# A change to a kernel

A Trainium2 kernel in raw Bass. Each change is traced through the code before it is run; then its result is given, and at the end why.

## The inputs

From the reference program:

~~~python
kernel_name = 'mk_prb_d2_jaxref_r8_c255a3'
~~~

The reference program's inputs, by name, type and shape:

~~~text
L0_attn_hidden_states: float32 [2, 1024, 256]
L0_attn_Wq: float32 [256, 256]
L0_attn_Wk: float32 [256, 256]
L0_attn_Wv: float32 [256, 256]
L0_attn_Wo: float32 [256, 256]
L0_attn_bank_weights: float32 [16, 4]
L0_attn_memories: float32 [4, 16, 16, 16]
L0_attn_memory_norms: float32 [4, 16, 16]
L0_ffn_w_gating: float32 [2, 256, 1024]
L0_ffn_w_linear: float32 [1024, 256]
L1_attn_wq: float32 [256, 3072]
L1_attn_wkv_a: float32 [256, 128]
L1_attn_wkv_b: float32 [64, 4096]
L1_attn_wo: float32 [2048, 256]
L1_attn_kv_norm_w: float32 [64]
L1_ffn_W_router: float32 [256, 8]
L1_ffn_W_gate: float32 [256, 688]
L1_ffn_W_up: float32 [256, 688]
L1_ffn_W_down: float32 [688, 256]
L1_ffn_sA_gate: float32 [256, 8]
L1_ffn_sB_gate: float32 [8, 688]
L1_ffn_sA_up: float32 [256, 8]
L1_ffn_sB_up: float32 [8, 688]
L1_ffn_sA_down: float32 [688, 8]
L1_ffn_sB_down: float32 [8, 256]
L1_ffn_A_gate: float32 [8, 256, 8]
L1_ffn_B_gate: float32 [8, 8, 688]
L1_ffn_A_up: float32 [8, 256, 8]
L1_ffn_B_up: float32 [8, 8, 688]
L1_ffn_A_down: float32 [8, 688, 8]
L1_ffn_B_down: float32 [8, 8, 256]
L1_ffn_expert_bias: float32 [8]
~~~

## The kernel

This version passes the check below. Parts that the changes do not touch are left out, as marked.

~~~python
import concourse.bass as bass
from concourse import mybir
from contextlib import ExitStack
B, T, D = 2, 1024, 256
H0, D0, NB = 16, 16, 4
HID = 1024
H, NOPE, ROPE, VD, KVR = 16, 128, 64, 128, 64
E, RANK, DFF = 8, 8, 688
CH = 512
NC = T // CH
TPC = CH // 128
# ... lines 12 to 17 stand in the diff
RING = 4
LAG = 3
ROWS_SLOT = (1, 5)
GELU_C, GELU_S = 0.044677734375, 0.796875
# ... lines 22 to 27 left out
def fused_two_layers(nc, x_in, const_in, wq0_in, wo0_in, mem_in, mnorm_in, mrow_in, bw_in, bwself_in,
# ... lines 29 to 33 left out
    with ctx:
        def sb(name, shape, dt=fp32):
            return ctx.enter_context(nc.sbuf_tensor(name, shape, dt))
        def sem(name):
            return ctx.enter_context(nc.semaphore(name))
        xg = sb("xg", [128, NC, TPC, D])
# ... lines 40 to 49 left out
        wq0 = sb("wq0", [128, KD, D])
        wo0 = sb("wo0", [128, KD, D])
# ... lines 52 to 59 left out
        wl8 = sb("wl8", [128, HID // 128, D], fp8)
        WQH = sb("WQH", [128, KD, H, 128], bf16)
        WQL = sb("WQL", [128, KD, H, 128], bf16)
        GH = sb("GH", [128, H // 2, D], bf16)
        GL = sb("GL", [128, H // 2, D], bf16)
        KVH = sb("KVH", [128, KD, 128], bf16)
# ... lines 66 to 81 stand in the diff
        LAT = sb("LAT", [128, T // 128, 130], bf16)
        XH = sb("XH", [128, KD, CH], bf16)
        XL = sb("XL", [128, KD, CH], bf16)
        nhalf = sb("nhalf", [128, TPC])
# ... lines 86 to 96 left out
        class Cut:
            def __init__(self):
                self.at = 0
            def take(self, words, dt=fp32):
                a = arena[:, self.at:self.at + words]
                self.at += words
                assert self.at <= ARENA, self.at
                return a if dt == fp32 else a.bitcast(dt)
        cut = Cut()
        r_wg = cut.take(KD * 2 * HID).rearrange("p (k g d) -> p k g d", k=KD, g=2)
        r_wl = cut.take(8 * D).rearrange("p (k d) -> p k d", k=8)
# ... lines 108 to 110 left out
        r_wo = cut.take(H * D).rearrange("p (h d) -> p h d", h=H)
        r_kva = cut.take(KD * 128).rearrange("p (k d) -> p k d", k=KD)
        r_gu = cut.take(KD * 2 * DFF).rearrange("p (k g d) -> p k g d", k=KD, g=2)
        r_wd = cut.take(NM * D).rearrange("p (m d) -> p m d", m=NM)
        r_lora = cut.take(DFF + D)
        r_bgu = cut.take(DFF)
        r_ad = cut.take(NM * 64).rearrange("p (m d) -> p m d", m=NM)
        r_bd = cut.take(D)
        r_wqT = cut.take(H * D).rearrange("p (h d) -> p h d", h=H)
        cut = Cut()
        QTH = cut.take(H * CH // 2, bf16).rearrange("p (h n) -> p h n", h=H)
        QTL = cut.take(H * CH // 2, bf16).rearrange("p (h n) -> p h n", h=H)
# ... lines 123 to 125 left out
        PH = cut.take(6 * CH // 2, bf16).rearrange("p (b n) -> p b n", b=6)
        PL = cut.take(6 * CH // 2, bf16).rearrange("p (b n) -> p b n", b=6)
        cv = cut.take(TPC * 66).rearrange("p (t c) -> p t c", t=TPC)
        ctok = cut.take(TPC * 128).rearrange("p (t c) -> p t c", t=TPC)
        cut = Cut()
        cut.at = H * CH
        ex = cut.take(KD * CH).rearrange("p (k n) -> p k n", k=KD)
        sig = cut.take(KD * CH).rearrange("p (k n) -> p k n", k=KD)
        sn = cut.take(4 * CH).rearrange("p (b n) -> p b n", b=4)
        rnorm = cut.take(CH // 2)
        rsplit = cut.take(CH // 2, bf16)
        gcp = cut.take(4 * CH, bf16).rearrange("p (b g n) -> p b g n", b=4, g=2)
        ucp = cut.take(4 * CH, bf16).rearrange("p (b g n) -> p b g n", b=4, g=2)
        inner = cut.take(2 * CH, bf16).rearrange("p (b g n) -> p b g n", b=2, g=2)
        tanhg = cut.take(2 * CH, bf16).rearrange("p (b g n) -> p b g n", b=2, g=2)
        act8 = cut.take(8 * CH // 4, fp8).rearrange("p (k n) -> p k n", k=8)
        combT = cut.take(KD * CH).rearrange("p (k n) -> p k n", k=KD)
        fb = cut.take(TPC * D // 2, bf16).rearrange("p (t d) -> p t d", t=TPC)
        xq8 = cut.take(KD * CH // 4, fp8).rearrange("p (k n) -> p k n", k=KD)
        l0_low = cut.at
        xn = cut.take(TPC * D).rearrange("p (t d) -> p t d", t=TPC)
        xnT = cut.take(KD * CH).rearrange("p (k n) -> p k n", k=KD)
        cut = Cut()
        th = cut.take(TPC * E).rearrange("p (t e) -> p t e", t=TPC)
        bi = cut.take(TPC * E).rearrange("p (t e) -> p t e", t=TPC)
        cmp1 = cut.take(TPC * 64).rearrange("p (t e f) -> p t e f", t=TPC, e=E)
        cmp2 = cut.take(TPC * 64).rearrange("p (t e f) -> p t e f", t=TPC, e=E)
        rank = cut.take(TPC * E).rearrange("p (t e) -> p t e", t=TPC)
# ... lines 154 to 161 stand in the diff
        kr1 = cut.take(TPC * 64).rearrange("p (t c) -> p t c", t=TPC)
        kr2 = cut.take(TPC * 64).rearrange("p (t c) -> p t c", t=TPC)
        kss = cut.take(TPC)
        knr = cut.take(TPC)
        tt = cut.take(2 * CH).rearrange("p (b n) -> p b n", b=2)
        a1 = cut.take(2 * CH).rearrange("p (b n) -> p b n", b=2)
        hf = cut.take(2 * CH).rearrange("p (b n) -> p b n", b=2)
# ... lines 169 to 176 stand in the diff
            return ps[:, bank + t // 2, (t % 2) * 256:(t % 2) * 256 + D]
        def token_major_all(bank):
            return ps[:, bank:bank + 2, :].rearrange("p b (t d) -> p (b t) d", t=2)
        loads = ["const", "small", "l0", "wg", "wl", "wq", "wqr", "wv", "kva", "gu", "wd", "tail"]
        ld = {n: sem("loaded_" + n) for n in loads}
        x_loaded = [sem(f"x_loaded{c}") for c in range(NC)]
        sums_ready = sem("sums_ready")
        prep_mm = sem("prep_mm")
        prep_hi = sem("prep_hi")
        prep_lo = sem("prep_lo")
        prep_dve = sem("prep_dve")
# ... lines 188 to 193 stand in the diff
        gu_ready gate_copied up_copied sq_ready inner_ready tanh_ready act8_ready norm_ready r_ready rbc_ready sn_ready comb_done
        combT_ready y0_ready y1_ready y1_added fb_ready ra_ready th_ready kvc_ready kvs_ready kss_ready knr_ready ktok_ready
        kT_ready kth_ready ktl_ready xaw_ready xawT_ready zh_ready zl_ready m_ready tt_ready hf_ready hh_ready hs_ready
        z_ready zw_ready z2T_ready z2h_ready z2l_ready y2_ready
# ... lines 198 to 201 left out
        S = {n: sem(n) for n in names}
        stored = sem("stored")
# ... lines 204 to 208 left out
        def unit_columns(c, u):
            return slice(min(at for _, _, at in UNITS[c][u]), CH)
        def unit_number(b, c, h, u):
            return (b * 11 + c * 3) * H + h * len(UNITS[c]) + u
        def score_bank(c, u):
            return 2 + u % RING if c else (2, 4, 5)[u]
        def weight_buffer(c, par, u):
            return u % RING if c else 3 * par + u
# ... lines 217 to 222 stand in the diff
            return i // TPC, i % TPC
        def first_unit(i, units):
            return [i - 7] if 0 <= i - 7 < units else []
        def row(c):
            return slice(c * CH, (c + 1) * CH)
        @block.sync
        def _(sp):
            def load(dst, src, name):
                sp.dma_start(dst, src).then_inc(ld[name], 16)
# ... lines 232 to 242 left out
            load(r_bgu, bgu_in, "tail")
            load(r_ad[0:FM[-1][1], NM - 1, :], ad_in[(NM - 1) * 128:DFF, :], "tail")
            load(r_gu.rearrange("p k g n -> p k (g n)"), wgu_in.rearrange("(k p) g n -> p k (g n)", p=128), "gu")
            load(r_wd[:, 0:NM - 1, :], wd_in[0:(NM - 1) * 128, :].rearrange("(m p) n -> p m n", p=128), "wd")
# ... lines 247 to 254 left out
                    if b + 1 < B:
                        sp.wait_ge(stored, 16 * (b * NC + c + 1))
                        sp.dma_start(xg[:, c], x_rows(b + 1, c)).then_inc(x_loaded[c], 16)
            sp.wait_ge(stored, 16 * B * NC)
# ... lines 259 to 264 stand in the diff
                    ts = slice(2 * g, 2 * g + 2)
                    pool.wait_ge(S["var_ready"], (n * 2 + l) * 2 + g + 1)
                    nc.gpsimd.tensor_tensor(rstd[:, ts], ve[:, ts], nhalf[:, ts], ALU.pow) \
                        .then_inc(S["rstd_ready"], 1)
# ... lines 269 to 325 left out
        BANKS = [("g", i) for i in range(H // 4)] + [("wq", i) for i in range(4)] \
            + [("gu", i) for i in range(4)] + [("wd", i) for i in range(NM // 2)]
# ... lines 328 to 331 left out
        def _(act):
            def load(dst, src, name):
                act.dma_start(dst, src).then_inc(ld[name], 16)
# ... lines 335 to 341 left out
            load(r_ad[:, 0:NM - 1, :], ad_in[0:(NM - 1) * 128, :].rearrange("(m p) n -> p m n", p=128), "tail")
            load(r_bd[0:64, :], bd_in, "tail")
            load(r_lora[0:72, :], lora_in, "gu")
            load(r_wd[0:FM[-1][1], NM - 1, :], wd_in[(NM - 1) * 128:DFF, :], "wd")
# ... lines 346 to 348 left out
            for i, (kind, j) in enumerate(BANKS):
# ... lines 350 to 359 left out
                if kind == "wq":
                    act.wait_ge(prep_mm, i + 1)
                    k, hh = j // 2, j % 2
                    nc.scalar.activation(WQH[:, k, 8 * hh:8 * hh + 8, 0:64],
                                         src.rearrange("p (h d) -> p h d", h=8), ACT.Copy, scale=SCALE) \
                        .then_inc(prep_hi, 1)
                elif kind == "g":
                    act.wait_ge(prep_mm, i + 1)
                    nc.scalar.copy(GH[:, 2 * j:2 * j + 2, :], src.rearrange("p (h d) -> p h d", h=2)) \
                        .then_inc(prep_hi, 1)
# ... lines 370 to 376 stand in the diff
                        nc.scalar.copy(WDH[:, 2 * j:2 * j + 2, :], r_wd[:, 2 * j:2 * j + 2, :]).then_inc(prep_hi, 1)
                    else:
                        w = FM[-1][1]
                        nc.scalar.copy(WDH[:, 2 * j, :], r_wd[:, 2 * j, :])
                        nc.scalar.copy(WDH[0:w, 2 * j + 1, :], r_wd[0:w, 2 * j + 1, :]).then_inc(prep_hi, 1)
            def layer0(n):
                act.wait_ge(S["xT_ready"], 2 * n + 1)
                nc.scalar.copy(xnT, ps[:, 6:8, :]).then_inc(S["xnT_ready"], 1)
# ... lines 385 to 387 left out
                def copies(q):
                    i = n * 4 + q
                    act.wait_ge(S["gu_ready"], i + 1)
                    nc.scalar.copy(gcp[:, q], ps[:, 2:4, :]).then_inc(S["gate_copied"], 1)
                    nc.scalar.copy(ucp[:, q], ps[:, 4:6, :]).then_inc(S["up_copied"], 1)
# ... lines 393 to 408 left out
                nc.scalar.copy(combT, ps[:, 6:8, :]).then_inc(S["combT_ready"], 1)
# ... lines 410 to 412 left out
                for g in range(2):
                    act.wait_ge(S["y0_ready"], 2 * n + g + 1)
                    nc.scalar.copy(fb[:, 2 * g:2 * g + 2], ps[:, 6 + g, :].rearrange("p (t d) -> p t d", t=2)) \
                        .then_inc(S["fb_ready"], 1)
            def layer1(n):
                b, c = n // NC, n % NC
                act.wait_ge(S["xT_ready"], 2 * n + 2)
                nc.scalar.copy(xnT, ps[:, 6:8, :]).then_inc(S["xnT_ready"], 1)
                act.wait_ge(S["ra_ready"], n + 1)
                nc.scalar.activation(th, token_major_all(0)[:, :, 0:E], ACT.Tanh, scale=0.5) \
                    .then_inc(S["th_ready"], 1)
# ... lines 424 to 430 stand in the diff
                    if m >= 2:
                        act.wait_ge(S["hf_ready"], i - 1)
                    nc.scalar.activation(tt[0:w, m % 2], ps[0:w, 2 + 2 * (m % 2), :], ACT.Tanh, scale=0.5) \
                        .then_inc(S["tt_ready"], 1)
                def hidden_high(m):
                    w = FM[m][1]
                    act.wait_ge(S["hf_ready"], n * NM + m + 1)
                    nc.scalar.copy(HH[0:w, m], hf[0:w, m % 2]).then_inc(S["hh_ready"], 1)
# ... lines 439 to 441 left out
                nc.scalar.copy(KTH[:, row(c)], ps[:, 7, :]).then_inc(S["kth_ready"], 1)
                hidden_high(0)
                hidden_high(1)
                for m in range(2, NM):
# ... lines 446 to 452 stand in the diff
                    if i >= 4:
                        act.wait_ge(S["qt_ready"], u - 3)
                    nc.scalar.copy(qtok[:, i % 4], ps[:, i % 2, :].rearrange("p (h c) -> p h c", h=4)) \
                        .then_inc(S["qn_ready"], 1)
                def q_high(i):
                    u, (q, t) = n * 16 + i, query_step(i)
                    act.wait_ge(S["qt_ready"], u + 1)
                    nc.scalar.copy(QTH[:, 4 * q:4 * q + 4, t * 128:t * 128 + 128],
# ... lines 461 to 480 left out
                def copy_context(h, par):
# ... lines 482 to 484 left out
                    nc.scalar.copy(cv[:, :, 0:65], context_bank(par)[:, :, 0:65]).then_inc(S["cv_ready"], 1)
                def context_high(pair):
                    act.wait_ge(S["ct_ready"], n * (H // 2) + pair + 1)
                    nc.scalar.copy(QTH[:, pair, :] if isinstance(pair, int) else
# ... lines 489 to 519 left out
        def _(dve):
            v = nc.vector
            count = [0]
            def own(ins):
                count[0] += 1
                ins.then_inc(prep_dve, 1)
                dve.wait_ge(prep_dve, count[0])
            k_link = [0]
            def linked(ins):
                k_link[0] += 1
                ins.then_inc(link, 1)
                dve.wait_ge(link, k_link[0])
            def row_stats(n, l, before=None):
                c = n % NC
                halves = [range(2 * g, 2 * g + 2) for g in range(2)]
                for g, ts in enumerate(halves):
                    if before:
                        before(g)
                    for t in ts:
                        ins = v.bn_stats(stats[:, t, :], xg[:, c, t, :])
                    if g:
                        linked(ins)
                for ts in halves:
                    for t in ts:
                        ins = v.bn_aggr(mv[:, t, :], stats[:, t, :])
                linked(ins)
                for g in range(2):
                    s = slice(2 * g, 2 * g + 2)
                    v.tensor_scalar(ve[:, s], mv[:, s, 1], LN_EPS, None, ALU.add).then_inc(S["var_ready"], 1)
            def normalise_rows(n, l):
                i, c = 2 * n + l, n % NC
                for g in range(2):
                    dve.wait_ge(S["rstd_ready"], 2 * i + g + 1)
                    for t in (2 * g, 2 * g + 1):
                        ins = v.tensor_scalar(xn[:, t, :], xg[:, c, t, :], mv[:, t, 0:1], rstd[:, t:t + 1],
                                              ALU.subtract, ALU.mult)
                    ins.then_inc(S["xn_ready"], 1)
            def add_adapter(i):
                kind, j = BANKS[i]
                dve.wait_ge(prep_mm, i + 1)
                if kind == "gu":
                    k, g = j // 2, j % 2
                    two = ps[:, bank_of(i):bank_of(i) + 2, :].rearrange("p b n -> p (b n)")[:, 0:DFF]
                    ins = v.scalar_tensor_tensor(r_gu[:, k, g, :], two, 1.0 / RANK, r_gu[:, k, g, :],
                                                 ALU.mult, ALU.add)
                else:
                    for a in range(2):
                        m = 2 * j + a
                        w = FM[m][1]
                        ins = v.scalar_tensor_tensor(r_wd[0:w, m, :], ps[0:w, bank_of(i), a * D:a * D + D],
                                                     1.0 / RANK, r_wd[0:w, m, :], ALU.mult, ALU.add)
                ins.then_inc(prep_sum, 1)
            for i, (kind, j) in enumerate(BANKS):
                src = ps[:, bank_of(i)]
                if i == H // 4:
                    dve.wait_ge(ld["small"], 48)
                    own(v.tensor_reduce(bsm[:, 0:1], bw[:, :], AX.X, ALU.max, negate=True))
                    own(v.tensor_reduce(bsm[:, 1:2], mrow[:, :], AX.X, ALU.add))
                    dve.wait_ge(prep_act, 2)
                    own(v.tensor_reduce(bsm[:, 2:3], bsm[:, 4:8], AX.X, ALU.add))
                    own(v.reciprocal(bsm[:, 3:4], bsm[:, 2:3]))
                    own(v.tensor_tensor(bsm[:, 9:10], bsm[:, 8:9], bsm[:, 3:4], ALU.mult))
# ... lines 582 to 590 left out
                    own(v.tensor_scalar(bankw[0:64, :], ps[0:64, 7, 0:1], MEM_EPS, bsm[:, 9:10], ALU.is_ge, ALU.mult))
                    v.tensor_copy(bankw[64:128, :], bankw[0:64, :])
                if i == H // 4 + 2:
                    dve.wait_ge(prep_act, 4)
                    for k in range(KD):
                        v.scalar_tensor_tensor(WQL[:, k, :, 64:128], r_wqr[:, k], SCALE, WQH[:, k, :, 64:128],
                                               ALU.mult, ALU.subtract)
                if i == H // 4 + 4:
                    dve.wait_ge(ld["kva"], 64)
# ... lines 600 to 614 stand in the diff
                    add_adapter(i + 1)
                if kind == "wq":
                    k, hh = j // 2, j % 2
                    dve.wait_ge(prep_hi, i + 1)
                    v.scalar_tensor_tensor(WQL[:, k, 8 * hh:8 * hh + 8, 0:64],
                                           src.rearrange("p (h d) -> p h d", h=8), SCALE,
                                           WQH[:, k, 8 * hh:8 * hh + 8, 0:64], ALU.mult, ALU.subtract) \
                        .then_inc(prep_lo, 1)
                elif kind == "g":
                    dve.wait_ge(prep_hi, i + 1)
                    v.tensor_tensor(GL[:, 2 * j:2 * j + 2, :], src.rearrange("p (h d) -> p h d", h=2),
                                    GH[:, 2 * j:2 * j + 2, :], ALU.subtract).then_inc(prep_lo, 1)
# ... lines 627 to 633 stand in the diff
                    for m in (2 * j, 2 * j + 1):
                        w = FM[m][1]
                        ins = v.tensor_tensor(WDL[0:w, m, :], r_wd[0:w, m, :], WDH[0:w, m, :], ALU.subtract)
                    ins.then_inc(prep_lo, 1)
            v.memset(stats[:, :, :], 0.0).then_inc(prep_done, 1)
            dve.wait_ge(prep_done, 1)
            def add_output(n, t):
                dve.wait_ge(S["o_ready"], n * TPC + t + 1)
                v.tensor_tensor(xg[:, n % NC, t], xg[:, n % NC, t], ps[:, output_bank(n, t), 0:D],
                                ALU.add) \
                    .then_inc(S["out_added"], 1)
            def layer0(n, prev):
# ... lines 646 to 658 left out
                for g in range(KD):
                    dve.wait_ge(S["e_ready"], KD * n + g + 1)
                    linked(v.tensor_scalar(ex[:, g], ex[:, g], 1.0, None, ALU.min))
                    ins = v.scalar_tensor_tensor(sig[:, g], ps[:, 6 + g, :], 1.0, ex[:, g], ALU.add, ALU.max)
                ins.then_inc(S["sig_ready"], 1)
# ... lines 664 to 670 left out
                def gelu_outer(*qs):
                    def step_of(ins):
                        k_link[0] += 1
                        ins.then_inc(link, 1)
# ... lines 675 to 697 left out
                linked(v.tensor_scalar(rnorm, ps[:, 6, 0:CH // 2], MEM_EPS, None, ALU.max))
                linked(v.reciprocal(rnorm, rnorm))
                linked(v.tensor_scalar(rnorm, rnorm, bankw[:, :], None, ALU.mult))
                for r in range(2):
                    ins = v.tensor_copy(rsplit[0:64, r * CH // 2:(r + 1) * CH // 2], rnorm[64 * r:64 * r + 64, :])
                linked(ins)
                for r in range(2):
                    tok = slice(r * CH // 2, (r + 1) * CH // 2)
                    ins = v.tensor_tensor(rsplit[64:128, tok], rnorm[64 * r:64 * r + 64, :], rsplit[0:64, tok],
                                          ALU.subtract)
                ins.then_inc(S["r_ready"], 1)
# ... lines 709 to 723 left out
                def add_feed_forward(g):
                    dve.wait_ge(S["fb_ready"], 2 * n + g + 1)
                    ts = slice(2 * g, 2 * g + 2)
# ... lines 727 to 730 left out
            def layer1(n):
                b, c = n // NC, n % NC
                dve.wait_ge(S["xnT_ready"], 2 * n + 2)
                linked(v.tensor_copy(XH[:, :, :], xnT))
                v.tensor_tensor(XL[:, :, :], xnT, XH[:, :, :], ALU.subtract) \
# ... lines 736 to 740 left out
                other = bi.unsqueeze(2).broadcast_to([128, TPC, E, E])
                v.tensor_tensor(cmp1, other, mine, ALU.is_gt)
                linked(v.tensor_tensor(cmp2, other, mine, ALU.is_equal))
# ... lines 744 to 753 left out
                for g in range(2):
                    a = token_major_all(0)[:, :, E + 64 * g:E + 64 * g + 64]
                    ins = v.tensor_tensor(xaw[:, :, 64 * g:64 * g + 64].rearrange("p t (e r) -> p t e r", e=E),
                                          a.rearrange("p t (e r) -> p t e r", e=E), by_rank, ALU.mult)
                ins.then_inc(S["xaw_ready"], 1)
                dve.wait_ge(S["kvs_ready"], n + 1)
                linked(v.tensor_tensor(ksq, kvs[:, :, 0:64], kvs[:, :, 0:64], ALU.mult))
                linked(v.tensor_reduce(kss, ksq, AX.X, ALU.add))
                v.tensor_scalar(kss, kss, 1.0 / KVR, RMS_EPS, ALU.mult, ALU.add).then_inc(S["kss_ready"], 1)
                cs, sn_t = cos[:, TPC * c:TPC * c + TPC, :], sin[:, TPC * c:TPC * c + TPC, :]
                v.tensor_tensor(kr1, kvs[:, :, 64:128], cs, ALU.mult)
# ... lines 765 to 772 stand in the diff
                v.tensor_tensor(ktok[:, :, 0:64], ktok[:, :, 0:64],
                                kvw[:, :].unsqueeze(1).broadcast_to([128, TPC, 64]), ALU.mult) \
                    .then_inc(S["ktok_ready"], 1)
                dve.wait_ge(S["ktok_ready"], n + 1)
                def hidden(m):
                    i, p, w = n * NM + m, m % 2, FM[m][1]
# ... lines 779 to 785 stand in the diff
                    dve.wait_ge(S["hh_ready"], n * NM + m + 1)
                    v.tensor_tensor(HL[0:w, m], hf[0:w, m % 2], HH[0:w, m], ALU.subtract) \
                        .then_inc(S["hs_ready"], 1)
                hidden(0)
# ... lines 790 to 792 left out
                linked(v.tensor_tensor(lat[:, :, 65:129], ktok[:, :, 0:64], lat[:, :, 0:64], ALU.subtract))
                dve.wait_ge(S["kth_ready"], n + 1)
                v.tensor_tensor(KTL[:, row(c)], ps[:, 7, :], KTH[:, row(c)], ALU.subtract) \
# ... lines 796 to 798 left out
                for m in range(2, NM):
                    hidden(m)
                    hidden_low(m)
                dve.wait_ge(S["z_ready"], n + 1)
                v.tensor_tensor(zw.rearrange("p t (e r) -> p t e r", e=E),
# ... lines 804 to 810 stand in the diff
                def rope_sin(i):
                    u, (q, t) = n * 16 + i, query_step(i)
                    src, p = qtok[:, i % 4], i % 2
                    sa = sin[:, TPC * c + t, 0:32].unsqueeze(1).broadcast_to([128, 4, 32])
# ... lines 815 to 827 left out
                def q_low(i):
                    u, (q, t) = n * 16 + i, query_step(i)
                    dve.wait_ge(S["qth_ready"], u + 1)
                    v.tensor_tensor(QTL[:, 4 * q:4 * q + 4, t * 128:t * 128 + 128],
                                    ps[:, 2 + i % 2, :].rearrange("p (h c) -> p h c", h=4),
                                    QTH[:, 4 * q:4 * q + 4, t * 128:t * 128 + 128], ALU.subtract) \
# ... lines 834 to 850 left out
                def p_low(h, par, u):
                    p, cols = weight_buffer(c, par, u), unit_columns(c, u)
                    dve.wait_ge(S["ph_ready"], unit_number(b, c, h, u) + 1)
                    v.tensor_tensor(PL[:, p, cols], ps[:, score_bank(c, u), cols], PH[:, p, cols], ALU.subtract) \
# ... lines 855 to 858 left out
                def context_low(pair):
                    dve.wait_ge(S["cth_ready"], n * (H // 2) + pair + 1)
                    at = (lambda q: q[:, pair, :]) if isinstance(pair, int) else \
                        (lambda q: q[:, bass.ds(pair, 1), :].rearrange("p a n -> p (a n)"))
                    v.tensor_tensor(at(QTL), ps[:, turned_bank(c, pair), :], at(QTH), ALU.subtract).then_inc(S["ctl_ready"], 1)
# ... lines 864 to 920 left out
        def _(pe):
            mm = nc.tensor.matmul
            waited = {"wq": ("wq", 32), "g": ("wv", 32), "gu": ("gu", 32), "wd": ("wd", 32)}
            for i, (kind, j) in enumerate(BANKS):
                name, value = waited[kind]
                pe.wait_ge(ld[name], value)
                if i == H // 4 + 1:
                    pe.wait_ge(ld["const"], 16)
                    pe.wait_ge(prep_dve, 2)
                    mm(ps[0:64, 7, 0:1], blk[0:64, :], bsm[:, 1:2], start=True, stop=True).then_inc(sums_ready, 1)
                if i == H // 4 + 7:
                    pe.wait_ge(prep_dve, 6)
                if i >= 4:
                    if i - 4 >= SUMS:
                        pe.wait_ge(prep_sum, i - 4 - SUMS + 1)
                    else:
                        pe.wait_ge(prep_lo, i - 4 + 1)
                dst = ps[:, bank_of(i), :]
                if kind == "wq":
                    k, hh = j // 2, j % 2
                    for a in range(8):
                        h = 8 * hh + a
                        last = mm(dst[:, 64 * a:64 * a + 64], r_wqT[:, h, 128 * k:128 * k + 128], r_wkT[:, h, :],
                                  start=True, stop=True)
                elif kind == "g":
                    for a in range(2):
                        for r in range(2):
                            h = 2 * (2 * j + a) + r
                            last = mm(ps[64 * r:64 * r + 64, bank_of(i), a * D:a * D + D], r_wvT[:, h, :],
                                      r_wo[:, h, :], start=True, stop=True)
                elif kind == "gu":
                    k, g = j // 2, j % 2
                    sa = r_lora[32 * g:32 * g + RANK, 128 * k:128 * k + 128]
                    for n0, n1 in ((0, 512), (512, DFF)):
                        last = mm(ps[:, bank_of(i) + n0 // 512, 0:n1 - n0], sa,
                                  r_lora[32 * g:32 * g + RANK, D + n0:D + n1], start=True, stop=True)
                else:
                    for a in range(2):
                        m0, w = FM[2 * j + a]
                        last = mm(dst[0:w, a * D:a * D + D], r_lora[64:64 + RANK, m0:m0 + w],
# ... lines 961 to 966 stand in the diff
                for i, ((lh, ll), (rh, rl_)) in enumerate(pairs):
                    mm(ps_out, lh, rh, start=start and i == 0, stop=False)
                    mm(ps_out, lh, rl_, start=False, stop=False)
                    last = mm(ps_out, ll, rh, start=False, stop=stop and i == len(pairs) - 1)
                return last
# ... lines 972 to 979 left out
            def output_half(n, i):
                t, half = i // 2, i % 2
                tok = slice(t * 128, t * 128 + 128)
# ... lines 983 to 986 left out
                if half == 0 and t >= 2 and n < B * NC - 1:
                    pe.wait_ge(S["out_added"], n * TPC + t - 1)
                last = split3(ps[:, output_bank(n, t), 0:D], [((QTH[:, h, tok], QTL[:, h, tok]), (GH[:, h, :], GL[:, h, :]))
                                                  for h in range(half * H // 4, (half + 1) * H // 4)],
                              start=half == 0, stop=half == 1)
                if half:
                    last.then_inc(S["o_ready"], 1)
            def layer0(n, prev):
# ... lines 995 to 1001 left out
                for g in range(KD):
                    for k in range(KD):
                        last = mm(ps[:, 6 + g, :], wq0[:, k, g * 128:g * 128 + 128], xnT[:, k, :],
                                  start=k == 0, stop=k == KD - 1)
                    last.then_inc(S["q_ready"], 1)
                def ffn0(q):
# ... lines 1008 to 1012 left out
                    for g in range(2):
                        for a in range(2):
                            h = 2 * q + a
                            for k in range(KD):
                                last = mm(ps[:, 2 + 2 * g + a, :], wg8[:, k, g, h * 128:h * 128 + 128],
# ... lines 1018 to 1023 left out
                for r in range(2):
                    for k in range(KD):
                        last = mm(ps[64 * r:64 * r + 64, 6, 0:CH // 2], mnorm[:, k, :],
                                  sig[:, k, r * CH // 2:(r + 1) * CH // 2], start=k == 0, stop=k == KD - 1)
# ... lines 1028 to 1031 left out
                def spread(j):
                    if j >= 4:
                        pe.wait_ge(S["sn_ready"], n * 8 + j - 3)
                    mm(ps[:, 2 + j % 4, :], selb[:, j, :], rsplit[:, :], start=True, stop=True) \
                        .then_inc(S["rbc_ready"], 1)
                def combine(j):
                    g, bank = j // 4, j % 4
                    pe.wait_ge(S["sn_ready"], n * 8 + j + 1)
                    mm(ps[:, 6 + g, :], mem[:, j, :], sn[:, j % 4], start=bank == 0, stop=bank == 3) \
# ... lines 1041 to 1053 left out
                for t in range(TPC):
                    for k in range(KD):
                        last = mm(token_major(6, t), combT[:, k, t * 128:t * 128 + 128], wo0[:, k, :],
# ... lines 1057 to 1060 left out
                for q in range(4):
                    pe.wait_ge(S["act8_ready"], n * 4 + q + 1)
                    for g in range(2):
                        for k in (2 * q, 2 * q + 1):
                            for t in (2 * g, 2 * g + 1):
                                last = mm(token_major(6, t), act8[:, k, t * 128:t * 128 + 128], wl8[:, k, :],
# ... lines 1067 to 1070 left out
            def layer1(n):
# ... lines 1072 to 1076 left out
                for t in range(TPC):
                    for k in range(KD):
                        last = mm(token_major(0, t)[:, 0:136], xnT[:, k, t * 128:t * 128 + 128], ra[:, k, :],
# ... lines 1080 to 1082 left out
                for t in range(TPC):
                    tok = slice(t * 128, t * 128 + 128)
                    last = split3(ps[:, 6, tok], [((XH[:, k, tok], XL[:, k, tok]), (KVH[:, k, :], KVL[:, k, :]))
                                                  for k in range(KD)])
                last.then_inc(S["kvc_ready"], 1)
                def gate_up(m):
# ... lines 1089 to 1104 stand in the diff
                for t in range(TPC):
# ... lines 1106 to 1112 stand in the diff
                for t in range(TPC):
                    last = nc.tensor.transpose(ps[:, 7, t * 128:t * 128 + 128], ktok[:, t, :], ident)
                last.then_inc(S["kT_ready"], 1)
                for m in range(2, NM):
# ... lines 1117 to 1119 left out
                def down(ms):
                    for m in ms:
                        w = FM[m][1]
                        pe.wait_ge(S["hs_ready"], n * NM + m + 1)
                        for t in range(TPC):
                            tok = slice(t * 128, t * 128 + 128)
                            split3(token_major(6, t), [((HH[0:w, m, tok], HL[0:w, m, tok]),
# ... lines 1127 to 1129 left out
                pe.wait_ge(S["hs_ready"], n * NM + NM)
                for t in range(TPC):
                    tok = slice(t * 128, t * 128 + 128)
                    last = split3(ps[:, 1, t * 64:t * 64 + 64],
                                  [((HH[0:w, m, tok], HL[0:w, m, tok]), (ADH[0:w, m, :], ADL[0:w, m, :]))
                                   for m, (_, w) in enumerate(FM)])
# ... lines 1136 to 1138 left out
                for t in range(TPC):
                    last = nc.tensor.transpose(ps[0:64, 0, t * 128:t * 128 + 128], zw[:, t, :], ident)
                last.then_inc(S["z2T_ready"], 1)
                down(range(4, NM))
# ... lines 1143 to 1151 stand in the diff
                    tok = slice(t * 128, t * 128 + 128)
                    if i >= 2:
                        pe.wait_ge(S["qn_ready"], u - 1)
                    split3(ps[:, i % 2, :],
                           [((XH[:, k, tok], XL[:, k, tok]),
# ... lines 1157 to 1177 left out
                def rough_scores(h, j):
                    t, half = j // (c + 1), j % (c + 1)
                    w = (t + 1) * 128 if half == c else 512
# ... lines 1181 to 1186 left out
                    last = mm(ps[:, bank, 0:w], query(QTH, h, t, t + 1), KTH[:, half * 512:half * 512 + w],
                              start=True, stop=half < c)
                    if half == c:
                        last = mm(ps[:, bank, w - 128:w], identb[:, :], maskb[:, :], start=False, stop=True)
                    last.then_inc(S["rough_ready"], 1)
                NU = len(UNITS[c])
                def scores(h, u):
                    if isinstance(h, int) and h == 0:
                        if u < 2:
                            pe.wait_ge(S["qtl_ready"], n * 16 + 15 + u)
                    elif not c:
                        pe.wait_ge(S["pl_ready"], unit_number(b, c, h, u) - NU + 1)
                    for k, (j, t0, at) in enumerate(UNITS[c][u]):
                        dst, key = ps[:, score_bank(c, u), at:at + (TPC - t0) * 128], slice(j * 128, j * 128 + 128)
                        qh, ql = query(QTH, h, t0, TPC), query(QTL, h, t0, TPC)
                        mm(dst, KTH[:, key], qh, start=k == 0, stop=False)
                        mm(dst, KTH[:, key], ql, start=False, stop=False)
                        mm(dst, KTL[:, key], qh, start=False, stop=False)
                        if j >= TPC * c:
                            mm(dst[:, 0:128], maskb[:, :], identb[:, :], start=False, stop=False)
                def less_max(h, par, u):
                    if u == 0:
                        pe.wait_ge(S["maxd_ready"], n * H + h + 1)
                    for k, (j, t0, at) in enumerate(UNITS[c][u]):
                        last = mm(ps[:, score_bank(c, u), at:at + (TPC - t0) * 128], onesb[:, :],
                                  maxd[:, par, t0:TPC, :].rearrange("p t c -> p (t c)"), start=False,
                                  stop=k == len(UNITS[c][u]) - 1)
                    last.then_inc(S["st_ready"], 1)
                def values(h, par, u, turned=None):
# ... lines 1216 to 1221 left out
                    for k, (j, t0, at) in enumerate(UNITS[c][u]):
                        for t in range(t0, TPC):
                            dst, tok = context_bank(par)[:, t, :], slice(at + (t - t0) * 128, at + (t - t0) * 128 + 128)
                            mm(dst[:, 0:65], PH[:, p, tok], LAT[:, j, 0:65], start=u == 0 and t == 0, stop=False)
                            mm(dst[:, 0:64], PH[:, p, tok], LAT[:, j, 65:129], start=False, stop=False)
                            last = mm(dst[:, 0:65], PL[:, p, tok], LAT[:, j, 0:65], start=False,
                                      stop=u == NU - 1 and t == TPC - 1)
                    last.then_inc(S["pv_done"], 1)
                def turn_context(pair):
                    pe.wait_ge(S["ctok_ready"], n * H + pair * 2 + 2)
                    if not isinstance(pair, int) or pair:
                        pe.wait_ge(S["ctl_ready"], n * (H // 2) + pair)
                    for t in range(TPC):
                        last = nc.tensor.transpose(ps[:, turned_bank(c, pair), t * 128:t * 128 + 128], ctok[:, t, :],
                                                   ident)
# ... lines 1237 to 1247 stand in the diff
                            values(h - 1, 1 - par, NU - LAG + u)
                        if pair is not None and u == (6 if c else 0):
                            turn_context(pair)
                for i in range(18):
# ... lines 1252 to 1311 left out
def kernel(**inputs):
# ... lines 1313 to 1319 left out
    for g in range(KD):
        for n in range(NB):
            for h in range(8):
                r = slice(h * D0, (h + 1) * D0)
# ... lines 1324 to 1326 left out
    wq = i["L1_attn_wq"].reshape(D, H, NOPE + ROPE)
    wkv = i["L1_attn_wkv_b"].reshape(KVR, H, NOPE + VD)
    a_gate = i["L1_ffn_A_gate"].transpose(1, 0, 2).reshape(D, E * RANK)
    a_up = i["L1_ffn_A_up"].transpose(1, 0, 2).reshape(D, E * RANK)
    lora = np.zeros((72, DFF + D), np.float32)
# ... lines 1332 to 1335 left out
    arrays = {
# ... lines 1337 to 1358 left out
        "bgu": np.concatenate([i["L1_ffn_B_gate"].reshape(64, DFF), i["L1_ffn_B_up"].reshape(64, DFF)], 0),
        "ad": i["L1_ffn_A_down"].transpose(1, 0, 2).reshape(DFF, 64),
        "bd": i["L1_ffn_B_down"].reshape(64, D),
# ... lines 1362 to 1364 left out
    ins, args = {}, []
    for name, a in arrays.items():
        a = np.ascontiguousarray(a)
        ins[name + "_dram"] = a
        args.append(nc.dram_tensor(name + "_dram", a.shape, mybir.dt.from_np(a.dtype), kind="ExternalInput").ap())
    args.append(nc.dram_tensor("out_dram", (B, T, D), mybir.dt.float32, kind="ExternalOutput").ap())
    fused_two_layers(nc, *args)
    r = run_bass_kernel_spmd(nc, [ins], core_ids=[0])
    return r.results[0]["out_dram"]
~~~

## The check

Each version is built for the chip and then run in the instruction-level simulator with its race detector on. The run must end, and the outputs must be finite and agree with the reference within bounds. A version can fail by a data race, a semaphore race, a deadlock, NaN or inf, wrong values, a read of memory that it has not written, or a refusal by the build. The simulator fills memory that was never written with NaN and refuses most reads of bytes that still belong to an earlier tile.

## Change 1, to the kernel above

~~~diff
--- before.py
+++ after.py
@@ -12,6 +12,9 @@
 KD = D // 128
 FM = [(m * 128, min(128, DFF - m * 128)) for m in range((DFF + 127) // 128)]
 NM = len(FM)
+FULL, REST = FM[-1]
+GUP = FULL + 64
+BGP = FULL + 128
 SCALE = (NOPE + ROPE) ** -0.5
 LN_EPS, MEM_EPS, RMS_EPS = 1e-5, 1e-6, 1e-6
 MASKED = -1e30
@@ -66,16 +69,16 @@
         KVL = sb("KVL", [128, KD, 128], bf16)
         kvw = sb("kvw", [128, KVR])
         ra = sb("ra", [128, KD, 136])
-        GUH = sb("GUH", [128, KD, 2, DFF], bf16)
-        GUL = sb("GUL", [128, KD, 2, DFF], bf16)
+        GUH = sb("GUH", [128, KD, 2, GUP], bf16)
+        GUL = sb("GUL", [128, KD, 2, GUP], bf16)
         WDH = sb("WDH", [128, NM, D], bf16)
         WDL = sb("WDL", [128, NM, D], bf16)
-        BGH = sb("BGH", [128, DFF], bf16)
-        BGL = sb("BGL", [128, DFF], bf16)
+        BG1 = sb("BG1", [128, 2, BGP], bf16)
+        BG2 = sb("BG2", [128, 2, BGP], bf16)
         ADH = sb("ADH", [128, NM, 64], bf16)
         ADL = sb("ADL", [128, NM, 64], bf16)
-        BDH = sb("BDH", [64, D], bf16)
-        BDL = sb("BDL", [64, D], bf16)
+        BD1 = sb("BD1", [128, D], bf16)
+        BD2 = sb("BD2", [128, D], bf16)
         ebias = sb("ebias", [128, E])
         KTH = sb("KTH", [128, T], bf16)
         KTL = sb("KTL", [128, T], bf16)
@@ -154,8 +157,7 @@
         wex = cut.take(TPC * E).rearrange("p (t e) -> p t e", t=TPC)
         den = cut.take(TPC)
         xaw = cut.take(TPC * 128).rearrange("p (t c) -> p t c", t=TPC)
-        ZH = cut.take(CH // 2, bf16)
-        ZL = cut.take(CH // 2, bf16)
+        Z = cut.take(CH, bf16).rearrange("p (g n) -> p g n", g=2)
         kvs = cut.take(TPC * 128).rearrange("p (t c) -> p t c", t=TPC)
         ktok = cut.take(TPC * 128).rearrange("p (t c) -> p t c", t=TPC)
         ksq = cut.take(TPC * 64).rearrange("p (t c) -> p t c", t=TPC)
@@ -169,8 +171,7 @@
         HH = cut.take(NM * CH // 2, bf16).rearrange("p (m n) -> p m n", m=NM)
         HL = cut.take(NM * CH // 2, bf16).rearrange("p (m n) -> p m n", m=NM)
         zw = cut.take(TPC * 64).rearrange("p (t c) -> p t c", t=TPC)
-        Z2H = cut.take(CH // 2, bf16)
-        Z2L = cut.take(CH // 2, bf16)
+        Z2 = cut.take(CH // 2, bf16)
         assert cut.at <= l0_low
         ps = ctx.enter_context(nc.psum_tensor("ps", [128, 8, 512], fp32))
         def token_major(bank, t):
@@ -188,6 +189,7 @@
         prep_act = sem("prep_act")
         prep_sum = sem("prep_sum")
         prep_done = sem("prep_done")
+        pads_set = sem("pads_set")
         half_set = sem("half_set")
         link = sem("dve_link")
         names = """var_ready rstd_ready xn_ready xT_ready xnT_ready xq8_ready xsplit_ready q_ready e_ready sig_ready
@@ -217,6 +219,8 @@
         def turned_bank(c, pair):
             final = isinstance(pair, int) and pair == H // 2 - 1
             return (3 if final else 7) if c else (2 if final else 3)
+        def expert_columns(g):
+            return [(slice(0, FULL), slice(0, FULL)), (slice(FULL + 64 * g, FULL + 64 * g + REST), slice(FULL, DFF))]
         def output_bank(n, t):
             return (0, 1, 4, 5)[t] if n == B * NC - 1 else t % 2
         def query_step(i):
@@ -259,6 +263,9 @@
         @block.gpsimd
         def _(pool):
             nc.gpsimd.memset(nhalf[:, :], -0.5).then_inc(half_set, 1)
+            for part in (GUH[:, :, :, DFF:GUP], GUL[:, :, :, DFF:GUP], BG1[:, :, FULL:BGP], BG2[:, :, FULL:BGP],
+                         BG2[64:128, 0, 0:FULL], BG2[0:64, 1, 0:FULL], BD2[64:128, :]):
+                nc.gpsimd.memset(part, 0.0).then_inc(pads_set, 1)
             pool.wait_ge(half_set, 1)
             def row_scales(n, l):
                 for g in range(2):
@@ -370,7 +377,7 @@
                 elif kind == "gu":
                     act.wait_ge(prep_sum, i + 1 - SUMS)
                     k, g = j // 2, j % 2
-                    nc.scalar.copy(GUH[:, k, g, :], r_gu[:, k, g, :]).then_inc(prep_hi, 1)
+                    nc.scalar.copy(GUH[:, k, g, 0:DFF], r_gu[:, k, g, :]).then_inc(prep_hi, 1)
                 else:
                     act.wait_ge(prep_sum, i + 1 - SUMS)
                     if j < NM // 2 - 1:
@@ -424,7 +431,9 @@
                 act.wait_ge(S["kvc_ready"], n + 1)
                 nc.scalar.copy(kvs, ps[:, 6, :].rearrange("p (t c) -> p t c", t=TPC)).then_inc(S["kvs_ready"], 1)
                 act.wait_ge(S["xawT_ready"], n + 1)
-                nc.scalar.copy(ZH, ps[:, 1, :]).then_inc(S["zh_ready"], 1)
+                for g in range(2):
+                    r = slice(64 * g, 64 * g + 64)
+                    nc.scalar.copy(Z[r, g], ps[r, 1, :]).then_inc(S["zh_ready"], 1)
                 def gate_tanh(m):
                     i, w = n * NM + m, FM[m][1]
                     act.wait_ge(S["m_ready"], i + 1)
@@ -446,7 +455,7 @@
                     gate_tanh(m)
                     hidden_high(m)
                 act.wait_ge(S["z2T_ready"], n + 1)
-                nc.scalar.copy(Z2H[0:64, :], ps[0:64, 0, :]).then_inc(S["z2h_ready"], 1)
+                nc.scalar.copy(Z2[0:64, :], ps[0:64, 0, :]).then_inc(S["z2h_ready"], 1)
                 def copy_queries(i):
                     u = n * 16 + i
                     act.wait_ge(S["qp_ready"], u + 1)
@@ -600,15 +609,23 @@
                     dve.wait_ge(ld["tail"], 64)
                     w = FM[-1][1]
                     v.tensor_copy(KVH[:, :, :], r_kva)
-                    v.tensor_copy(BGH[:, :], r_bgu)
+                    dve.wait_ge(pads_set, 7)
+                    for g in range(2):
+                        for half in (slice(0, 64), slice(64, 128)):
+                            for dst, src_cols in expert_columns(g):
+                                v.tensor_copy(BG1[half, g, dst], r_bgu[64 * g:64 * g + 64, src_cols])
                     v.tensor_copy(ADH[:, 0:NM - 1, :], r_ad[:, 0:NM - 1, :])
                     v.tensor_copy(ADH[0:w, NM - 1, :], r_ad[0:w, NM - 1, :])
-                    own(v.tensor_copy(BDH[:, :], r_bd[0:64, :]))
+                    v.tensor_copy(BD1[64:128, :], r_bd[0:64, :])
+                    own(v.tensor_copy(BD1[0:64, :], r_bd[0:64, :]))
                     v.tensor_tensor(KVL[:, :, :], r_kva, KVH[:, :, :], ALU.subtract)
-                    v.tensor_tensor(BGL[:, :], r_bgu, BGH[:, :], ALU.subtract)
+                    for g in range(2):
+                        r = slice(64 * g, 64 * g + 64)
+                        for dst, src_cols in expert_columns(g):
+                            v.tensor_tensor(BG2[r, g, dst], r_bgu[r, src_cols], BG1[r, g, dst], ALU.subtract)
                     v.tensor_tensor(ADL[:, 0:NM - 1, :], r_ad[:, 0:NM - 1, :], ADH[:, 0:NM - 1, :], ALU.subtract)
                     v.tensor_tensor(ADL[0:w, NM - 1, :], r_ad[0:w, NM - 1, :], ADH[0:w, NM - 1, :], ALU.subtract)
-                    own(v.tensor_tensor(BDL[:, :], r_bd[0:64, :], BDH[:, :], ALU.subtract))
+                    own(v.tensor_tensor(BD2[0:64, :], r_bd[0:64, :], BD1[0:64, :], ALU.subtract))
                 if kind == "gu" and j == 0:
                     add_adapter(i)
                 if kind in ("gu", "wd") and i + 1 < len(BANKS):
@@ -627,7 +644,7 @@
                 elif kind == "gu":
                     k, g = j // 2, j % 2
                     dve.wait_ge(prep_hi, i + 1)
-                    v.tensor_tensor(GUL[:, k, g, :], r_gu[:, k, g, :], GUH[:, k, g, :], ALU.subtract) \
+                    v.tensor_tensor(GUL[:, k, g, 0:DFF], r_gu[:, k, g, :], GUH[:, k, g, 0:DFF], ALU.subtract) \
                         .then_inc(prep_lo, 1)
                 else:
                     dve.wait_ge(prep_hi, i + 1)
@@ -765,8 +782,10 @@
                 v.tensor_tensor(kr2[:, :, 0:32], kvs[:, :, 96:128], sn_t[:, :, 0:32], ALU.mult)
                 linked(v.tensor_tensor(kr2[:, :, 32:64], kvs[:, :, 64:96], sn_t[:, :, 32:64], ALU.mult))
                 v.tensor_tensor(ktok[:, :, 64:128], kr1, kr2, ALU.add)
-                dve.wait_ge(S["zh_ready"], n + 1)
-                v.tensor_tensor(ZL, ps[:, 1, :], ZH, ALU.subtract).then_inc(S["zl_ready"], 1)
+                for g in range(2):
+                    r, other = slice(64 * g, 64 * g + 64), slice(64 - 64 * g, 128 - 64 * g)
+                    dve.wait_ge(S["zh_ready"], 2 * n + g + 1)
+                    v.tensor_tensor(Z[other, g], ps[r, 1, :], Z[r, g], ALU.subtract).then_inc(S["zl_ready"], 1)
                 dve.wait_ge(S["knr_ready"], n + 1)
                 linked(v.tensor_tensor(ktok[:, :, 0:64], kvs[:, :, 0:64],
                                        knr.unsqueeze(2).broadcast_to([128, TPC, 64]), ALU.mult))
@@ -779,7 +798,8 @@
                     dve.wait_ge(S["tt_ready"], i + 1)
                     linked(v.scalar_tensor_tensor(a1[0:w, p], tt[0:w, p], 1.0, ps[0:w, 2 + 2 * p, :],
                                                   ALU.add, ALU.mult))
-                    v.scalar_tensor_tensor(hf[0:w, p], a1[0:w, p], 0.5, ps[0:w, 3 + 2 * p, :],
+                    up = ps[0:w, 3 + 2 * p, :] if m < NM - 1 else ps[64:64 + w, 2 + 2 * p, :]
+                    v.scalar_tensor_tensor(hf[0:w, p], a1[0:w, p], 0.5, up,
                                            ALU.mult, ALU.mult).then_inc(S["hf_ready"], 1)
                 def hidden_low(m):
                     w = FM[m][1]
@@ -804,7 +824,7 @@
                                 ps[:, 1, 0:TPC * 64].rearrange("p (t e r) -> p t e r", t=TPC, e=E),
                                 by_rank, ALU.mult).then_inc(S["zw_ready"], 1)
                 dve.wait_ge(S["z2h_ready"], n + 1)
-                v.tensor_tensor(Z2L[0:64, :], ps[0:64, 0, :], Z2H[0:64, :], ALU.subtract) \
+                v.tensor_tensor(Z2[64:128, :], ps[0:64, 0, :], Z2[0:64, :], ALU.subtract) \
                     .then_inc(S["z2l_ready"], 1)
                 dve.wait_ge(S["y2_ready"], n + 1)
                 linked(v.tensor_tensor(xg[:, c], xg[:, c], token_major_all(6), ALU.add))
@@ -961,6 +981,7 @@
                                   r_lora[64:64 + RANK, DFF:DFF + D], start=True, stop=True)
                 last.then_inc(prep_mm, 1)
             pe.wait_ge(prep_done, 1)
+            pe.wait_ge(pads_set, 7)
             pe.wait_ge(ld["l0"], 64)
             pe.wait_ge(ld["kva"], 64)
             def split3(ps_out, pairs, start=True, stop=True):
@@ -1089,16 +1110,22 @@
                     m0, w = FM[m]
                     if m >= 2:
                         pe.wait_ge(S["hf_ready"], n * NM + m - 1)
+                    if m == NM - 1:
+                        split3(ps[:, 2 + 2 * (m % 2), :],
+                               [((GUH[:, k, :, m0:GUP], GUL[:, k, :, m0:GUP]), (XH[:, k, :], XL[:, k, :]))
+                                for k in range(KD)], stop=False)
+                        return
                     for g in range(2):
                         split3(ps[0:w, 2 + 2 * (m % 2) + g, :],
                                [((GUH[:, k, g, m0:m0 + w], GUL[:, k, g, m0:m0 + w]), (XH[:, k, :], XL[:, k, :]))
                                 for k in range(KD)], stop=False)
                 def gate_up_experts(m):
                     m0, w = FM[m]
+                    rest = m == NM - 1
                     for g in range(2):
-                        r = slice(64 * g, 64 * g + 64)
-                        last = split3(ps[0:w, 2 + 2 * (m % 2) + g, :],
-                                      [((BGH[r, m0:m0 + w], BGL[r, m0:m0 + w]), (ZH[r, :], ZL[r, :]))], start=False)
+                        dst = ps[:, 2 + 2 * (m % 2) + (0 if rest else g), :]
+                        mm(dst, BG1[:, g, m0:m0 + 128], Z[:, g, :], start=False, stop=False)
+                        last = mm(dst, BG2[:, g, m0:m0 + 128], Z[:, g, :], start=False, stop=g == 1 or not rest)
                     last.then_inc(S["m_ready"], 1)
                 gate_up(0)
                 pe.wait_ge(S["xaw_ready"], n + 1)
@@ -1106,7 +1133,7 @@
                     last = nc.tensor.transpose(ps[:, 1, t * 128:t * 128 + 128], xaw[:, t, :], ident)
                 last.then_inc(S["xawT_ready"], 1)
                 gate_up(1)
-                pe.wait_ge(S["zl_ready"], n + 1)
+                pe.wait_ge(S["zl_ready"], 2 * n + 2)
                 gate_up_experts(0)
                 gate_up_experts(1)
                 pe.wait_ge(S["ktok_ready"], n + 1)
@@ -1143,9 +1170,8 @@
                 pe.wait_ge(S["z2l_ready"], n + 1)
                 for t in range(TPC):
                     tok = slice(t * 128, t * 128 + 128)
-                    last = split3(token_major(6, t),
-                                  [((Z2H[0:64, tok], Z2L[0:64, tok]), (BDH[:, :], BDL[:, :]))], start=False,
-                                  stop=t % 2 == 1)
+                    mm(token_major(6, t), Z2[:, tok], BD1[:, :], start=False, stop=False)
+                    last = mm(token_major(6, t), Z2[:, tok], BD2[:, :], start=False, stop=t % 2 == 1)
                 last.then_inc(S["y2_ready"], 1)
                 def project(i):
                     u, (q, t) = n * 16 + i, query_step(i)
@@ -1237,11 +1263,11 @@
                     last.then_inc(S["ct_ready"], 1)
                 def step(h, par, pair=None, turned=None, first=False, last=False):
                     for u in range(NU):
-                        scores(h, u)
-                        less_max(h, par, u)
                         if not last:
                             for j in units(u):
                                 rough_scores(h + 1, j)
+                        scores(h, u)
+                        less_max(h, par, u)
                         if u >= LAG:
                             values(h, par, u - LAG, turned)
                         elif not first:
~~~

### Trace

1. The hunks in order.
- Constants: FULL, REST = 640, 48; GUP = 704; BGP = 768.
- SBUF: GUH/GUL widen to 704; BGH/BGL become BG1/BG2 `[128, 2, 768]`; BDH/BDL become BD1/BD2 on 128 partitions.
- Arena: ZH/ZL become Z (512 words); Z2H/Z2L become Z2 (256 words).
- New semaphore `pads_set`; helper `expert_columns`; seven Pool memsets.
- ACT: GUH copy limited to 0:688; two Z copies from bank 1; one Z2 copy.
- DVE prep: BG1, BG2, BD1, BD2. GUL limited to 0:688.
- DVE layer1: two low parts into Z; `up` of m=5 from bank 4, partitions 64:112; low part into Z2[64:128].
- PE: wait on `pads_set`; gate/up of m=5 packed into bank 4; experts and `y2` with two matmuls each; `zl_ready` at 2n+2; `rough_scores(h + 1, j)` moved ahead of `scores` and `less_max`.

2. Are the pads written before use, and by how many increments? The loop tuple has seven parts: GUH, GUL, BG1, BG2, BG2, BG2, BD2. Each memset increments by 1, so `wait_ge(pads_set, 7)` means all seven have completed. The Trainium skill (GPSIMD Engine Reference) says a Pool completion covers all eight cores. DVE waits for 7 before writing BG1, whose columns 640:688 and 704:752 overlap the memset 640:768. GUH's memset covers 688:704 and ACT writes 0:688, which are disjoint. The memsets come first on Pool with no wait, so these waits cannot block.

3. Coverage of BG1. For g=0, both halves get columns 0:640 and 640:688; for g=1, 0:640 and 704:752. With the memset of 640:768, all of 0:768 is written in both g. BG2: g=0 rows 0:64 get the difference, rows 64:128 get zero from `BG2[64:128, 0, 0:FULL]`; g=1 is mirrored; columns 640:768 start at zero on every row. BD2 has rows 0:64 computed and 64:128 zero. No stale bytes remain.

4. DVE read-after-write in prep. BG2 reads BG1 after `own(v.tensor_copy(BD1[0:64, :], ...))`, whose increment on the same in-order engine follows the BG1 copies and is waited for. The number of `own` calls stays two in this block, and PE's `prep_dve` values 2 and 6, which count earlier `own` calls, keep their meaning.

5. The expert algebra. g=0: Z[0:64,0] = high and Z[64:128,0] = low. BG1 has the high weight on both halves, giving hi·H + lo·H; BG2 adds hi·L. g=1: `other` = slice(0, 64), high rows are 64:128, and BG2[64:128,1] holds L. These are exactly split3's three products. Z2 with BD1 and BD2 repeats this with high on 0:64. Closed.

6. Z synchronisation. Per n, ACT increments `zh_ready` twice; DVE waits 2n+1, then 2n+2. n=0: 1, 2; n=1: 3, 4; n=3: 7, 8. DVE increments `zl_ready` twice and PE waits 2n+2. Writes: ACT to Z[0:64,0] and Z[64:128,1], DVE to Z[64:128,0] and Z[0:64,1], all disjoint.

7. Bank 1: can DVE's g=0 read of ps[0:64] meet ACT's g=1 read of ps[64:128]? Yes, in time. The Trainium skill (PSUM) says a collision is per bank × 32-partition quadrant, and different quadrants of one bank ran clean. Quadrants 0,1 against 2,3 are apart. DVE's g=1 read waits for ACT's second copy. Closed.

8. Packed m=5. `GUH[:, k, :, 640:704]` is [128, 2, 64], 128 stationary columns: gate in 0:48, zero in 48:64, up in 64:112, zero in 112:128. BG1 column 640+64 = 704 puts up at output row 64, which matches. The partition dim is dim 0 and two free dims are one step pattern, so it is encodable. Output bank is 2 + 2·1 = 4, all 128 rows, start on the first product only. Experts: g=0 stop False, g=1 stop True, both into bank 4, no new start. For m<5, dst is bank + g, m0:m0+128 ≤ 640, stop True each. Closed.

9. WAR on bank 4: PE waits `hf_ready` n·6+4, meaning m=3 has finished with it. ACT tanh reads rows 0:48 and DVE waits `tt_ready` before either read, so they do not collide. The second instruction has SBUF `a1` at partition 0 and PSUM `up` at 64. The quadrant rule (VectorE page) concerns two SBUF inputs; here there is one. Passing code also has `rnorm[64:128]` with `rsplit[0:64]`, so the builder admits differing starts. 64+48 = 112 is in range.

10. Arena lifetimes. Z keeps the 512 words of ZH+ZL; Z2 is smaller, so `cut.at <= l0_low` still holds. Z's last read is `gate_up_experts(5)`, and Z2's is `y2`, both ahead of `project` on PE; `qtok` and QTH writes follow PE's `qp_ready` and later signals. Closed. SBUF grows by 256 + 3392 bytes per partition; the total cannot be formed, as ARENA is left out.

11. The reordered step. Does rough(1, j) lack a wait that `scores(0, 0)` carried (`qtl_ready` n·16+15)? Head 1 lies in q=0, written by steps i=0..3, the same writes that rough(0, j) reads; `first_unit` issues those from i=7. Hence QTH for head 1 is already ordered by the preceding rough work.

12. Does rough(h+1, 0) lose `maxd_ready` n·H+h+1 as protection of its bank? The bank choice and waits are in left-out lines 1181-1186, and DVE's reduction order is left out too. A loss needs that block to omit a wait at j=0; nothing printed shows it.

13. Deadlock through the move? Rough at u may need a reduction of a rough issued earlier, whose DVE predecessors need `scores` of earlier u, already issued. A cycle needs more roughs in one u than free banks. c=0 has 4 roughs over 3 units and c=1 has 8 over 8, so at an even spread at most two fall in one u. No printed line forms a cycle. Scores banks 2, 4, 5 (or 2..5) keep their own waits ahead of them.

14. Other moved reads: `less_max` still follows its `scores` in the same bank group, and `values` still comes after both, so accumulation flags per bank keep their order as far as printed.

15. Weighing. The packing, padding and counts all close. The riskiest new access is the m=5 `up` read at ps[64:112, 4], closed by BG1/GUH placing up at output row 64 and by `tt_ready`. The remaining doubt is the hidden waits of `rough_scores` after the reorder, as a race or a hang, then the three-dimensional stationary operand and space. The forecast is a pass.

Verdict before the run: it passes the check (chance of passing: 77 in 100).

### Result

The version was refused by the build.

~~~text
AssertionError: matmul: the stationary operand (lhsT) lowers to [[2816, 128], [704, 2], [1, 64]], which must be a [K, M] pattern with exactly one free dimension (got 3 dims including the partition dim); slice or rearrange lhsT so its free dims merge (the compiler back end: "RHS AP can only have one free dimension")
  line 1309, in _: layer1(n)
  line 1144, in layer1: gate_up(m)
  line 1114, in gate_up: split3(ps[:, 2 + 2 * (m % 2), :],
  line 989, in split3: mm(ps_out, lh, rh, start=start and i == 0, stop=False)
~~~

## Trying a fix

The refused operand is `GUH[:, k, :, m0:GUP]`, which the change added to `gate_up`. Its row is KD·2·GUP = 2·2·704 = 2816 elements; taking 64 columns from each g leaves dims [704, 2] and [1, 64]. The step of 704 is not 64, so they cannot merge, and this lhsT allows one free dimension. Step 8 took them for one pattern. `GUL` has the same slip; `BG1`, `BG2` and `Z2` slices have one. A repair can make gate and up remainders adjacent. Storing up's remainder at 0:48, zeros at 48:64 and its full columns at 64:704 puts all 128 wanted columns at flat 640:768 without growing the tensors. Both writers, the pads and the reads for m < 5 must follow; split matmuls would lose the packing.

~~~diff
--- before.py
+++ after.py
@@ -222,4 +222,8 @@
         def expert_columns(g):
             return [(slice(0, FULL), slice(0, FULL)), (slice(FULL + 64 * g, FULL + 64 * g + REST), slice(FULL, DFF))]
+        def gate_up_columns(g):
+            if g == 0:
+                return [(slice(0, DFF), slice(0, DFF))]
+            return [(slice(64, GUP), slice(0, FULL)), (slice(0, REST), slice(FULL, DFF))]
         def output_bank(n, t):
             return (0, 1, 4, 5)[t] if n == B * NC - 1 else t % 2
@@ -264,5 +268,6 @@
         def _(pool):
             nc.gpsimd.memset(nhalf[:, :], -0.5).then_inc(half_set, 1)
-            for part in (GUH[:, :, :, DFF:GUP], GUL[:, :, :, DFF:GUP], BG1[:, :, FULL:BGP], BG2[:, :, FULL:BGP],
+            for part in (GUH[:, :, 0, DFF:GUP], GUH[:, :, 1, REST:64], GUL[:, :, 0, DFF:GUP], GUL[:, :, 1, REST:64],
+                         BG1[:, :, FULL:BGP], BG2[:, :, FULL:BGP],
                          BG2[64:128, 0, 0:FULL], BG2[0:64, 1, 0:FULL], BD2[64:128, :]):
                 nc.gpsimd.memset(part, 0.0).then_inc(pads_set, 1)
@@ -378,5 +383,7 @@
                     act.wait_ge(prep_sum, i + 1 - SUMS)
                     k, g = j // 2, j % 2
-                    nc.scalar.copy(GUH[:, k, g, 0:DFF], r_gu[:, k, g, :]).then_inc(prep_hi, 1)
+                    for dst, cols in gate_up_columns(g):
+                        ins = nc.scalar.copy(GUH[:, k, g, dst], r_gu[:, k, g, cols])
+                    ins.then_inc(prep_hi, 1)
                 else:
                     act.wait_ge(prep_sum, i + 1 - SUMS)
@@ -610,5 +617,5 @@
                     w = FM[-1][1]
                     v.tensor_copy(KVH[:, :, :], r_kva)
-                    dve.wait_ge(pads_set, 7)
+                    dve.wait_ge(pads_set, 9)
                     for g in range(2):
                         for half in (slice(0, 64), slice(64, 128)):
@@ -645,6 +652,7 @@
                     k, g = j // 2, j % 2
                     dve.wait_ge(prep_hi, i + 1)
-                    v.tensor_tensor(GUL[:, k, g, 0:DFF], r_gu[:, k, g, :], GUH[:, k, g, 0:DFF], ALU.subtract) \
-                        .then_inc(prep_lo, 1)
+                    for dst, cols in gate_up_columns(g):
+                        ins = v.tensor_tensor(GUL[:, k, g, dst], r_gu[:, k, g, cols], GUH[:, k, g, dst], ALU.subtract)
+                    ins.then_inc(prep_lo, 1)
                 else:
                     dve.wait_ge(prep_hi, i + 1)
@@ -982,5 +990,5 @@
                 last.then_inc(prep_mm, 1)
             pe.wait_ge(prep_done, 1)
-            pe.wait_ge(pads_set, 7)
+            pe.wait_ge(pads_set, 9)
             pe.wait_ge(ld["l0"], 64)
             pe.wait_ge(ld["kva"], 64)
@@ -1113,10 +1121,13 @@
                     if m == NM - 1:
                         split3(ps[:, 2 + 2 * (m % 2), :],
-                               [((GUH[:, k, :, m0:GUP], GUL[:, k, :, m0:GUP]), (XH[:, k, :], XL[:, k, :]))
+                               [((GUH[:, k, :, :].rearrange("p g n -> p (g n)")[:, m0:m0 + 128],
+                                  GUL[:, k, :, :].rearrange("p g n -> p (g n)")[:, m0:m0 + 128]),
+                                 (XH[:, k, :], XL[:, k, :]))
                                 for k in range(KD)], stop=False)
                         return
                     for g in range(2):
+                        at = m0 + 64 * g
                         split3(ps[0:w, 2 + 2 * (m % 2) + g, :],
-                               [((GUH[:, k, g, m0:m0 + w], GUL[:, k, g, m0:m0 + w]), (XH[:, k, :], XL[:, k, :]))
+                               [((GUH[:, k, g, at:at + w], GUL[:, k, g, at:at + w]), (XH[:, k, :], XL[:, k, :]))
                                 for k in range(KD)], stop=False)
                 def gate_up_experts(m):
~~~

Flat columns 640:768 now lower to one free dimension: gate at 0:48, zeros, up at 64:112, zeros, as the output rows require. Space is unchanged. Nine memsets match both waits for 9, and each bank still gives one increment to `prep_hi` and `prep_lo`. For m < 5, up slices end at 704 or earlier. The main risk left is what the early refusal hid, chiefly the moved `rough_scores` with its unprinted waits. Chance of passing: 77 in 100.

The patched version failed with a data race.

~~~text
RaceCondition: Serialization hazard (Pool instruction with Q7 core 4 writing SBUF partitions 64-79 then Pool instruction with Q7 core 0 writing SBUF partitions 64-79): the earlier instruction is Pool instruction #11 and engine Pool is only synchronized with Pool instructions through #4 when the current instruction issues; two Q7 cores both reading, or both writing, the same 16 SBUF partitions at the same time can corrupt data and hang the Pool engine (seen on trn2 hardware). Make the Pool engine wait for the earlier instruction's completion before it issues the current one.
Earlier instruction:
I-88 :  PL Memset out=[dt.bfloat16@BG2_set+640:[[1536, 128], [768, 2], [1, 128]]] mode=Const constant=0  update:S[pads_set]++1
Current instruction:
I-89 :  PL Memset out=[dt.bfloat16@BG2_set+98304:[[1536, 64], [1, 640]]] mode=Const constant=0  update:S[pads_set]++1
~~~

### A second try, on top of the first

The first fault is gone: the build accepts the operands, and a fault that it hid now shows. The current instruction, I-89, is the memset of `BG2[64:128, 0, 0:FULL]`: offset 98304 is 64·1536 and its pattern has 64 partitions. Q7 cores are counted from the start partition, so its core 0 writes partitions 64-79. The earlier I-88, over `BG2[:, :, FULL:BGP]` with 128 partitions, writes them with core 4. `then_inc(pads_set, 1)` alone holds nothing back, since Pool never waits on it. The change's half-height pads set this off; `BD2[64:128, :]` has the same slip. Either Pool waits between them, or all memsets cover 128 partitions. The latter suits: DVE already waits for the pads before writing `BG2` and `BD2`. Seven memsets then suffice, so both waits return to 7.

~~~diff
--- before.py
+++ after.py
@@ -269,6 +269,5 @@
             nc.gpsimd.memset(nhalf[:, :], -0.5).then_inc(half_set, 1)
             for part in (GUH[:, :, 0, DFF:GUP], GUH[:, :, 1, REST:64], GUL[:, :, 0, DFF:GUP], GUL[:, :, 1, REST:64],
-                         BG1[:, :, FULL:BGP], BG2[:, :, FULL:BGP],
-                         BG2[64:128, 0, 0:FULL], BG2[0:64, 1, 0:FULL], BD2[64:128, :]):
+                         BG1[:, :, FULL:BGP], BG2[:, :, :], BD2[:, :]):
                 nc.gpsimd.memset(part, 0.0).then_inc(pads_set, 1)
             pool.wait_ge(half_set, 1)
@@ -617,5 +616,5 @@
                     w = FM[-1][1]
                     v.tensor_copy(KVH[:, :, :], r_kva)
-                    dve.wait_ge(pads_set, 9)
+                    dve.wait_ge(pads_set, 7)
                     for g in range(2):
                         for half in (slice(0, 64), slice(64, 128)):
@@ -990,5 +989,5 @@
                 last.then_inc(prep_mm, 1)
             pe.wait_ge(prep_done, 1)
-            pe.wait_ge(pads_set, 9)
+            pe.wait_ge(pads_set, 7)
             pe.wait_ge(ld["l0"], 64)
             pe.wait_ge(ld["kva"], 64)
~~~

Every pad memset now starts at partition 0 and spans 128, so each Q7 core keeps its own 16 partitions and no pair of them conflicts. The larger zero fills are overwritten by DVE only after `wait_ge(pads_set, 7)`, and seven parts match both counts; a count too high would hang, and one too low on DVE would race. Space is unchanged. The run may have stopped before the layers, so the moved `rough_scores` and its left-out waits remain the main doubt. Chance of passing: 77 in 100.

The patched version passed the check.

The run confirms both repairs together in the simulator; the patched version was not run on a chip. The patch cures both faults, and the packed m=5 matmuls stay. It gives up the half-height clears: Pool now zeroes all of `BG2` and `BD2`, parts of which DVE later overwrites. The second try named full height as the only alternative to a wait; a common start at partition 0 is enough, so the height of `BG2[0:64, 1, 0:FULL]` was not itself a fault. The gate/up copies for g=1 are now two each on ACT and DVE. No wait is added, and no other printed place needs mending. The passing run also covers the moved `rough_scores`, though not alone.

## Why change 1 failed

The first rule comes from the build's own assertion: outside `perf_mode=DoubleRow`, a stationary operand lowers to one free dimension. Two packed slices, as here, merge into one only when the outer step equals the inner count times the inner step. Before the change, each gate or up tile was a slice of a single g, so the question never arose.

The second rule is the checker's, and the Trainium skill (GPSIMD Engine Reference) gives its ground: the next Pool instruction can start on one Q7 core while another still works on the previous one. Cores are counted from the operand's start partition. Two Pool instructions whose start partitions differ can therefore put two cores on the same 16 partitions, even where their columns are disjoint. Where their partitions overlap in that way, a wait by Pool that covers the earlier completion, or one common start partition, keeps the cores apart; instructions on disjoint partitions do not meet. Before the change the only memset printed at the head of Pool's program was that of `nhalf`, over all 128 partitions, with a wait on `half_set` behind it.

On a chip. The build refuses this version, so no program exists and nothing reaches a chip.

The trace in hindsight. Step 8 went wrong. It had the right shape, [128, 2, 64], and called it encodable without computing the merge. The other printed stationary operands, such as `XH[:, k, tok]` and `QTH[:, h, tok]`, have one free dimension, so this form was new to the kernel. Step 15 listed the operand as a leftover doubt, although step 8 had closed it, and its sentence that the packing and padding all close is false for both faults.

Step 2 missed the second fault. It counted the seven increments and used the rule that a completion covers all eight cores, which serves DVE and PE as waiters. It never asked what orders one memset against the next on Pool, where nothing waits on `pads_set`, nor compared their start partitions. The first try kept those half-height memsets and raised the count to nine.

The doubts of steps 12 and 13 about the reordered `rough_scores` concern lines that the tries leave unchanged, and the patched version passed the simulator.

To carry over. When a change packs two slices into one matmul's stationary operand, write out its step and count pairs and merge them: an outer step that differs from the inner count times the inner step leaves a second free dimension, which this builder refuses outside `perf_mode=DoubleRow`.
